# A change to a kernel

A Trainium2 kernel in raw Bass. Each change is traced through the code before it is run; then its result is given, and at the end why.

## The inputs

From the reference program:

~~~python
kernel_name = 'mk_gnn_resnorm_d4_gnn_r64_961fe4'
~~~

The reference program's inputs, by name, type and shape:

~~~text
x: float32 [50000, 256]
src: int32 [25000]
dst: int32 [25000]
edge_attr_64: float32 [25000, 64]
edge_weight: float32 [25000]
L0_gnn_W: float32 [512, 256]
L0_gnn_b: float32 [256]
L1_gnn_W: float32 [256, 256]
L1_gnn_A: float32 [1, 576]
L2_gnn_ln6_g: float32 [256]
L2_gnn_ln6_b: float32 [256]
L2_gnn_W6: float32 [256, 256]
L2_gnn_b6: float32 [256]
L2_gnn_ln7_g: float32 [256]
L2_gnn_ln7_b: float32 [256]
L2_gnn_W7: float32 [256, 256]
L2_gnn_b7: float32 [256]
L2_gnn_Wp: float32 [256, 256]
L2_gnn_bp: float32 [256]
L3_gnn_W1: float32 [256, 256]
L3_gnn_att_src1: float32 [4, 64]
L3_gnn_att_dst1: float32 [4, 64]
L3_gnn_b1: float32 [256]
L3_gnn_W2: float32 [256, 256]
L3_gnn_att_src2: float32 [4, 64]
L3_gnn_att_dst2: float32 [4, 64]
L3_gnn_b2: float32 [256]
~~~

## The kernel

This version passes the check below. Parts that the changes do not touch are left out, as marked.

~~~python
from contextlib import ExitStack
import concourse.bass as bass
from concourse import mybir
F32 = mybir.dt.float32
BF16 = mybir.dt.bfloat16
I32 = mybir.dt.int32
ALU = mybir.AluOpType
ACT = mybir.ActivationFunctionType
AX = mybir.AxisListType
P = 128
D = 256
N = 50000
# ... lines 13 to 15 left out
HID = D // HEADS
CREDIT = 16
SLOTS = 4
GT = 2
# ... lines 20 to 30 left out
SCORES = 2 * HEADS
# ... lines 32 to 36 left out
LN_EPS = 1e-5
# ... lines 38 to 41 left out
        def sb(name, shape, dt=F32):
            return ctx.enter_context(nc.sbuf_tensor(name, shape, dt))
# ... lines 44 to 86 left out
        gcn_nodes(nc, g, last=False)
        edge_pass(nc, g, "gcn", g["h7"], 0)
        gcn_nodes(nc, g, last=True)
        edge_scores(nc, g, HEADS)
        edge_pass(nc, g, "gat", g["p1"], SCORES)
        gat_nodes(nc, g, last=False, out=None)
        edge_scores(nc, g, HEADS)
        edge_pass(nc, g, "gat", g["p2"], SCORES)
        gat_nodes(nc, g, last=True, out=out)
# ... lines 96 to 110 left out
    def sb(self, name, shape, dt=F32):
        return self.ctx.enter_context(self.nc.sbuf_tensor(name + self.tag, shape, dt))
# ... lines 113 to 118 left out
def chain(eng, sem):
    n = [0]
    def link(ins):
        n[0] += 1
        ins.then_inc(sem, 1)
# ... lines 124 to 127 left out
def weights(nc, a, g):
    with Phase(nc) as ph:
# ... lines 130 to 136 left out
        bias = ph.sb("bias", [1, 2, D])
# ... lines 138 to 142 left out
        loaded, zeroed, done, transposed, vecs = (ph.sem(n) for n in ("loaded", "zeroed", "done", "transposed", "vecs"))
        moved, split = ph.sem("moved"), ph.sem("split")
        names = (("w1", "L1_gnn_W", "w1T"), ("w6", "L2_gnn_W6", "w6T"), ("w7", "L2_gnn_W7", "w7T"), ("wp", "L2_gnn_Wp", "wpT"))
        loads = [0]
        with nc.Block() as block:
# ... lines 148 to 186 left out
            def _(pe):
                pe.wait_ge(zeroed, 3)
                pe.wait_ge(loaded, 16 * loads[0])
# ... lines 190 to 206 left out
            def _(dve):
# ... lines 208 to 213 left out
                dve.wait_ge(loaded, 16 * loads[0])
# ... lines 215 to 218 left out
                for k in range(2):
                    for c in range(2):
                        last = dve.tensor_scalar(brow[:, k, c, :], brow[:, k, c, :], lncol[:, 2 + k, c:c + 1], None, ALU.mult)
                link(last)
                for w, base in ((g["g1w"], 0), (g["g2w"], 2)):
                    for k in range(2):
                        for c in range(2):
                            last = dve.tensor_tensor(prod[:, c, base + k, :], w[:, c, 0:D], att[:, base + k, :], ALU.mult)
                link(last)
                for w, base in ((g["g1w"], 0), (g["g2w"], 2)):
                    for k in range(2):
                        for c in range(2):
                            last = dve.tensor_reduce(w[:, c, D + k * HEADS:D + (k + 1) * HEADS],
                                                     prod[:, c, base + k, :].rearrange("p (h c) -> p h c", h=HEADS),
                                                     AX.X, ALU.add)
                link(last)
                link(dve.tensor_copy(parts[:, :, 0, :], bias[:]))
                link(dve.tensor_tensor(rest[:, :, 0, :], bias[:], parts[:, :, 0, :], ALU.subtract))
                link(dve.tensor_copy(parts[:, :, 1, :], rest[:, :, 0, :]))
                link(dve.tensor_tensor(rest[:, :, 1, :], rest[:, :, 0, :], parts[:, :, 1, :], ALU.subtract))
# ... lines 239 to 246 left out
                for k, (c, w) in enumerate((("c6", "w6T"), ("c7", "w7T"))):
                    dve.tensor_copy(g[c][:], pb[:, k, :])
                    for i in range(2):
                        last = dve.tensor_scalar(g[w][:, i, :], g[w][:, i, :], lncol[:, k, i:i + 1], None, ALU.mult)
                link(last)
def edge_tables(nc, a, g):
    full = E // (2 * P)
    tail = E - full * 2 * P
    with Phase(nc) as ph:
# ... lines 256 to 259 left out
        before = ph.sb("before", [EROWS, 2], I32)
# ... lines 261 to 283 left out
        (ready, loaded, done, turned, filled, idxed, told, read, ptrs, attrd, bases) = (
            ph.sem(n) for n in ("ready", "loaded", "done", "turned", "filled", "idxed", "told", "read",
                                "ptrs", "attrd", "bases"))
# ... lines 287 to 291 left out
        with nc.Block() as block:
# ... lines 293 to 370 left out
            def _(dve):
# ... lines 372 to 396 left out
                for h in range(2):
                    s = slice(h * P, (h + 1) * P)
                    dve.tensor_tensor_scan(rank[:, s], ones[:, s], tstart[:, s], -1.0, ALU.mult, ALU.add)
                dve.tensor_scalar(g["startR"][:], first[:], -BIG, None, ALU.mult)
                dve.tensor_scalar(g["endR"][:], lastf[:], -BIG, None, ALU.mult)
                dve.tensor_reduce(anyone[:, 0:1], first[:], AX.X, ALU.max)
                link(dve.tensor_reduce(anyone[:, 1:2], lastf[:], AX.X, ALU.max))
                for k in range(2):
                    dve.tensor_scalar(anyf[:, k, :], ones[:, 0:SCORES], anyone[:, k:k + 1], -BIG, ALU.mult, ALU.mult)
                dve.tensor_scalar(anyf[:, 2, :], ones[:, 0:SCORES], anyone[:, 0:1], 1.0, ALU.not_equal, ALU.mult)
                dve.tensor_scalar(g["insideR"][:], first[:], -1.0, 1.0, ALU.mult, ALU.add)
                heads = first[:].rearrange("q (h i) -> q h i", h=2)[:, :, 0]
                dve.tensor_scalar(cont[:], heads, -1.0, 1.0, ALU.mult, ALU.add)
                link(dve.tensor_copy(node0[:], rows["dst"][:].rearrange("q (h i) -> q h i", h=2)[:, :, 0]))
                link(dve.tensor_tensor(rep[:], beforef[:], node0[:], ALU.not_equal))
                link(dve.tensor_tensor(rep[:], rep[:], cont[:], ALU.mult))
                link(dve.tensor_scalar(key[:], node0[:], 1.0, None, ALU.add))
                link(dve.tensor_tensor(key[:], key[:], cont[:], ALU.mult))
                link(dve.tensor_scalar(key[:], key[:], -1.0, None, ALU.add))
                for h in range(2):
                    dve.tensor_scalar(diag[:, h, :], g["ident"][0:EROWS, 0:EROWS], key[:, h:h + 1], None, ALU.mult)
                link(dve.tensor_scalar(beforef[:], rep[:], -float(FAR), float(FAR), ALU.mult, ALU.add))
                link(dve.tensor_tensor(beforef[:], beforef[:], node0[:], ALU.add))
# ... lines 420 to 430 left out
                link(dve.tensor_scalar(rowf[:], g["first"][:], -float(FAR), float(FAR), ALU.mult, ALU.add))
                link(dve.tensor_tensor(rowf[:], rowf[:], g["dst"][:, 0:ETILES], ALU.add))
                link(dve.tensor_copy(fdst[:], rowf[:]))
                dve.wait_ge(bases, 2)
                link(dve.tensor_tensor(rowf[:], tbase[:], g["rank"][:], ALU.add))
# ... lines 436 to 451 left out
                for h in range(2):
                    for o in range(2):
                        last = dve.tensor_scalar(g["same"][:, h, o, :], prow[0:EROWS, o, 0:EROWS], key[:, h:h + 1],
                                                 cont[:, h:h + 1], ALU.is_equal, ALU.mult)
                link(last)
                for k in range(4):
# ... lines 458 to 460 left out
                    link(dve.tensor_tensor(t[:], t[:], spread(aerow[:].rearrange("p (a c) -> p a c", a=1), [P, q4, EDIM]), ALU.mult))
                    dve.tensor_reduce(g["ee"][:, k * q4:(k + 1) * q4], t[:], AX.X, ALU.add).then_inc(attrd, 1)
# ... lines 463 to 471 left out
def edge_pass(nc, g, kind, table, beside):
    last_row, width = table.shape[0] - 1, table.shape[1]
    slots = 2 * HALF
    with Phase(nc) as ph:
# ... lines 476 to 484 left out
        (cleared, idx_ready, hot_ready, multiplied, copied, none_ready, none_stored) = (
            ph.sem(n) for n in ("cleared", "idx_ready", "hot_ready", "multiplied", "copied", "none_ready", "none_stored"))
        out = g["pieces"][0:EPAD, :].rearrange("(t r) c -> r t c", r=P)
        with nc.Block() as block:
# ... lines 489 to 500 left out
            def _(dve):
# ... lines 502 to 508 left out
                with dve.Fori(0, EITER) as i:
                    for h in range(2):
                        for j in range(h * HALF, (h + 1) * HALF):
# ... lines 512 to 514 left out
                            if kind in ("attention", "gcn"):
                                w = g["exs"][:, t, 0] if kind == "attention" else g["ew"][:, t]
                                ins = dve.tensor_scalar(onehot[:, j, :], g["iota"][:], rank, w, ALU.is_equal, ALU.mult)
                            else:
                                if kind == "gat" and j % HALF == 0:
                                    dve.wait_ge(gathered[h], (i + 1) * HALF * 16)
                                if kind == "gat":
                                    row = rows[:, j, 0:D].rearrange("p (h c) -> p h c", h=HEADS)
                                    ex = g["exs"][:, t, :].rearrange("p a h -> p (a h)").unsqueeze(2)
                                    dve.tensor_tensor(row, row, ex.to_broadcast([P, HEADS, HID]), ALU.mult)
# ... lines 525 to 527 left out
                                ins = dve.tensor_scalar(onehot[:, j, :], g["iota"][:], rank, None, ALU.is_equal)
                            ins.then_inc(hot_ready, 1)
# ... lines 530 to 534 left out
            def _(pe):
                pe.sem_inc(multiplied, slots)
                with pe.Fori(0, EITER) as i:
                    for j in range(slots):
# ... lines 539 to 541 left out
                        pe.wait_ge(copied, i * slots + j + 1)
                        pe.matmul(acc[j % 2][:], onehot[:, j, :], rows[:, j, :], start=True, stop=True).then_inc(multiplied, 1)
            @block.scalar
            def _(act):
                act.sem_inc(copied, 2)
                with act.Fori(0, EITER) as i:
                    for h in range(2):
                        act.wait_ge(stored[h], (i + 1) * 16)
                        for j in range(h * HALF, (h + 1) * HALF):
                            act.wait_ge(multiplied, (i + 1) * slots + j + 1)
                            act.activation(sums[:, h, j - h * HALF, :], acc[j % 2][:], ACT.Copy).then_inc(copied, 1)
            @block.sync
            def _(sp):
# ... lines 555 to 558 left out
                with sp.Fori(0, EITER) as i:
                    for h in range(2):
                        sp.wait_ge(copied, i * slots + (h + 1) * HALF + 2)
# ... lines 562 to 566 left out
def merge_pieces(nc, g):
    with Phase(nc) as ph:
# ... lines 569 to 572 left out
        with nc.Block() as block:
# ... lines 574 to 595 left out
            def _(dve):
                dve.memset(target[:], 0.0).then_inc(cleared, 1)
                dve.wait_ge(got, 32)
                for o in range(2):
                    dve.wait_ge(summed, o + 1)
                    dve.tensor_tensor(target[:, o, :], target[:, o, :], sums[o][0:EROWS, :], ALU.add).then_inc(added, 1)
def edge_scores(nc, g, heads):
    slots = 2 * HALF
    gat = heads > 1
    with Phase(nc) as ph:
# ... lines 606 to 632 left out
        idx_ready, done, scored, turned, exped, loaded, spread, spread_turned = (
            ph.sem(n) for n in ("idx_ready", "done", "scored", "turned", "exped", "loaded", "spread", "spread_turned"))
        with nc.Block() as block:
# ... lines 636 to 649 left out
            def _(dve):
# ... lines 651 to 655 left out
                def spreads(start):
                    for n, c in enumerate(columns):
                        last = dve.tensor_tensor_scan(dstR[:, n, :], g["insideR"][:], firstR[:, :, c],
                                                      0.0 if start is None else start[:, n:n + 1], ALU.mult, ALU.add)
# ... lines 660 to 664 left out
                dve.tensor_tensor_scan(dcarry[:, 1:EROWS + 1], g["insiderow"][0:ncols, :], drow[:], 0.0,
                                       ALU.mult, ALU.add).then_inc(spread, 1)
# ... lines 667 to 680 left out
                for h in range(heads):
                    last = dve.tensor_tensor(score[:, h, :], srcs[:, :, h], dsts[:, ncols - heads + h, :], ALU.add)
                link(last)
                if gat:
                    link(dve.tensor_tensor(selfs[:], dsts[:, 0:HEADS, :], dsts[:, HEADS:SCORES, :], ALU.add))
                    link(dve.scalar_tensor_tensor(selfs[:], selfs[:], 0.2, selfs[:], ALU.mult, ALU.max))
                else:
                    link(dve.tensor_tensor(score[:, 0, :], score[:, 0, :], g["ee"][:], ALU.add))
                dve.scalar_tensor_tensor(score[:], score[:], 0.2, score[:], ALU.mult, ALU.max).then_inc(scored, 1)
# ... lines 690 to 693 left out
                def scans(start):
                    for h in range(heads):
                        dve.tensor_tensor_scan(fwd[:, h, :], g["startR"][:], scoreR[:, h, :],
                                               -BIG if start is None else start[:, 0, h:h + 1], ALU.add, ALU.max)
                        last = dve.tensor_tensor_scan(bwd[:, h, ::-1], g["endR"][:, ::-1], scoreR[:, h, ::-1],
                                                      -BIG if start is None else start[:, 1, h:h + 1], ALU.add, ALU.max)
# ... lines 700 to 705 left out
                dve.tensor_tensor_scan(carryrow[0:heads, 0, 1:EROWS + 1], g["startrow"][0:heads, :], endrow[0:heads, 0, :],
                                       -BIG, ALU.add, ALU.max)
                rev = slice(EROWS - 1, None, -1)
                dve.tensor_tensor_scan(carryrow[0:heads, 1, rev], g["endrow"][0:heads, ::-1], endrow[0:heads, 1, ::-1],
                                       -BIG, ALU.add, ALU.max).then_inc(scored, 1)
# ... lines 711 to 719 left out
                if gat:
                    link(dve.tensor_tensor(most[:], most[:], selfs[:], ALU.max))
                    dve.tensor_tensor(selfs[:], selfs[:], most[:], ALU.subtract)
                dve.tensor_tensor(score[:], score[:], most[:], ALU.subtract).then_inc(scored, 1)
                dve.wait_ge(exped, 1)
                if gat:
                    for h in range(heads):
                        last = dve.tensor_tensor(selfs[:, h, :], selfs[:, h, :], g["first"][:], ALU.mult)
                    link(last)
                    for h in range(heads):
                        dve.tensor_copy(g["exd"][:, :, HEADS + h], selfs[:, h, :])
                        dve.tensor_tensor(g["exd"][:, :, h], selfs[:, h, :], score[:, h, :], ALU.add)
# ... lines 732 to 773 left out
class Steps:
    def __init__(self, eng, sem):
        self.eng, self.sem, self.base, self.n = eng, sem, 0, 0
    def mark(self, ins):
        self.n += 1
        ins.then_inc(self.sem, 1)
# ... lines 780 to 782 left out
    def link(self, ins):
        self.wait(self.mark(ins))
def in_turn(eng, stages, steps=None, links=0):
    last = max(lag for lag, _ in stages)
    fill = -(-last // SLOTS)
    def step(i, r):
        running = []
        for lag, f in stages:
            if not isinstance(i, int) or 0 <= i * SLOTS + r - lag < NGROUPS:
                running.append(f(i * SLOTS + (r - lag), (r - lag) % SLOTS, i + ((r - lag) // SLOTS + 1)))
        running = [f for f in running if f is not None]
        while running:
            running = [f for f in running if next(f, StopIteration) is not StopIteration]
    for i in range(fill):
        for r in range(SLOTS):
            step(i, r)
    with eng.Fori(fill, NITER) as i:
        if steps:
            before = steps.n
            steps.base, steps.n = before + (i - fill) * (SLOTS * links), 0
        for r in range(SLOTS):
            step(i, r)
        if steps:
            assert steps.n == SLOTS * links, steps.n
    if steps:
        steps.base, steps.n = before + (NITER - fill) * (SLOTS * links), 0
    for r in range(last):
        step(NITER, r)
class Nodes:
    def __init__(self, nc, ph, g, loads, stores, signals):
        self.nc, self.ph, self.g = nc, ph, g
        self.in_bufs = {k: ph.sb(k, [P, SLOTS, GT, table.shape[1]]) for k, table, *_ in loads}
        self.loads, self.stores = loads, stores
        self.pieces = ph.sb("cb", [P, SLOTS, GT, CW])
        self.idx = ph.sb("idxs", [P, SLOTS * GT], I32)
        self.loaded = {k: [ph.sem(f"loaded_{k}{s}") for s in range(SLOTS)] for k, *_ in loads}
        self.got = [ph.sem(f"got{s}") for s in range(SLOTS)]
        self.stored = {k: [ph.sem(f"stored_{k}{s}") for s in range(SLOTS)] for k, *_ in stores}
# ... lines 821 to 826 left out
        self.sig = {k: ph.sem(k) for k in signals}
    def start(self, eng, *signals):
        for k in signals:
            eng.sem_inc(self.sig[k], CREDIT)
    def done(self, ins, signal):
        ins.then_inc(self.sig[signal], 1)
    def need(self, eng, signal, n, back=0):
        eng.wait_ge(self.sig[signal], n + (1 + CREDIT - back))
# ... lines 835 to 840 left out
    def gathers(self, pool):
        def f(n, s, turn):
            pool.wait_ge(self.idx_ready, n + 1)
            carry_wait(pool, self.passed)
            for j in range(GT):
                pool.indirect_dma_start(self.pieces[:, s, j, :], None, self.g["pieces"],
                                        bass.IndirectOffsetOnAxis(self.idx[:, s * GT + j:s * GT + j + 1], 0),
                                        bounds_check=EPAD, oob_is_err=False).then_inc(self.got[s], 16)
        return f
    def scatters(self, pool, sc):
# ... lines 851 to 854 left out
        def scatter(n, s, turn):
# ... lines 856 to 858 left out
            for j in range(GT):
                pool.indirect_dma_start(self.g["firsts"], bass.IndirectOffsetOnAxis(self.slots[:, s * GT + j:s * GT + j + 1], 0),
                                        sc[:, s, j, :], None, bounds_check=EPAD - 1,
# ... lines 862 to 865 left out
    def gather(self, pool, sc=None, lag=0):
        if sc is None:
            in_turn(pool, [(0, self.gathers(pool))])
            return
        for k in range(SLOTS * GT):
            c = (16 + k) * SCORES
            pool.dma_start(self.g["credit"][:, c:c + SCORES], self.g["zero"][:]).then_inc(self.scattered[k // GT], 16)
        indices, scatter = self.scatters(pool, sc)
        in_turn(pool, [(lag, scatter), (0, self.gathers(pool)), (lag - 1, indices)])
        for s in range(SLOTS):
            pool.wait_ge(self.scattered[s], (NITER + 1) * 16 * GT)
# ... lines 877 to 881 left out
    def start_stores(self, sp):
        c = 0
        for k, *_ in self.stores:
# ... lines 885 to 887 left out
    def traffic(self, sp):
        self.start_stores(sp)
        def load(k, table, free):
            def f(n, s, turn):
                self.need(sp, free, n, back=SLOTS)
# ... lines 893 to 899 left out
        moves = [(lag + 1, load(k, table, free)) for k, table, free, lag in self.loads]
        moves += [(lag + SLOTS + 1, store(*x)) for *x, lag in self.stores]
        in_turn(sp, moves)
        for k, *_ in self.stores:
# ... lines 904 to 922 left out
def times(pe, bank, xT, w, lo, hi, first=True, last=True):
    for j in range(GT):
        for c in range(2):
            ins = pe.matmul(bank[:, j, 0:hi - lo], xT[:, (c * GT + j) * P:(c * GT + j + 1) * P], w[:, c, lo:hi],
                            start=first and c == 0, stop=last and c == 1)
    return ins
def carry_wait(eng, sem):
    eng.sem_inc(sem, 1)
def stats(dve, steps, y, st, mv, n, signal):
    for j in range(GT):
        last = dve.bn_stats(st[:, j, :], y[:, j, :])
    mark = steps.mark(last)
    yield
    steps.wait(mark)
    carry_wait(dve, n.passed_v)
    for j in range(GT):
        last = dve.bn_aggr(mv[:, j, :], st[:, j, :])
    n.done(last, signal)
def normalise(dve, steps, out, y, mv, std, rstd, done):
    mark = steps.mark(dve.reciprocal(rstd, std))
    yield
    steps.wait(mark)
    for j in range(GT):
        last = dve.tensor_scalar(out[:, j, :], y[:, j, :], mv[:, j, 0:1], rstd[:, j:j + 1], ALU.subtract, ALU.mult)
    done(last)
def scaled(dve, steps, n, h, mv, std, small, dis):
    mark = steps.mark(dve.reciprocal(small[:, 0], std))
    dve.tensor_copy(h[:, :, D], dis)
    yield
    steps.wait(mark)
    mark = steps.mark(dve.tensor_tensor(small[:, 1], small[:, 0], dis, ALU.mult))
    yield
    steps.wait(mark)
    n.done(dve.scalar_tensor_tensor(small[:, 2], mv[:, :, 0], -1.0, small[:, 1], ALU.mult, ALU.mult), "z")
def sage_nodes(nc, g, x):
    with Phase(nc) as ph:
        x1 = ph.sb("x1", [P, SLOTS, GT, D])
        sc = ph.sb("sc", [P, SLOTS, GT, SCORES])
        n = Nodes(nc, ph, g, [("x", x, "sum", 4)], [("x1", g["x1"], x1, "x1", 6), ("sc", g["scores"], sc, "out", 6)],
                  ("mean", "turned", "copied", "product", "relu", "squares", "norm", "y", "std", "x1", "out", "inv", "sum"))
# ... lines 963 to 969 left out
        inv, std, rstd = (ph.sb(k, [P, SLOTS, GT]) for k in ("inv", "std", "rstd"))
        st = ph.sb("st", [P, SLOTS, GT, 6])
        mv = ph.sb("mv", [P, SLOTS, GT, 2])
# ... lines 973 to 975 left out
        with nc.Block() as block:
# ... lines 977 to 980 left out
            def _(pool):
                n.gather(pool, sc, 6 + SLOTS + 1)
            @block.tensor
            def _(pe):
                n.start(pe, "turned", "product")
                def transposes(m, s, k):
                    n.need_load(pe, "x", k, s)
                    n.need(pe, "copied", m, back=2)
# ... lines 989 to 991 left out
                def products(m, s, k):
                    n.need(pe, "copied", m)
                    n.need(pe, "relu", m, back=2)
# ... lines 995 to 1001 left out
                in_turn(pe, [(1, transposes), (2, products)])
            @block.scalar
            def _(act):
                n.start(act, "mean", "copied", "relu", "squares", "norm", "std")
                def means(m, s, k):
                    n.need(act, "inv", m)
                    n.need(act, "turned", m, back=SLOTS)
# ... lines 1009 to 1011 left out
                def copies(m, s, k):
                    n.need(act, "turned", m)
                    n.need(act, "product", m, back=SLOTS)
                    act.activation(xT[:, s, :], px[s % 2][:], ACT.Copy)
                    n.done(act.activation(mT[:, s, :], pm[s % 2][:], ACT.Copy), "copied")
                def relus(m, s, k):
                    n.need(act, "product", m)
                    n.need(act, "x1", m, back=SLOTS)
# ... lines 1020 to 1025 left out
                    n.done(act.activation(norm[:, s, :], sq[:, s, :], ACT.Sqrt), "norm")
                def stds(m, s, k):
                    n.need(act, "y", m)
                    n.need(act, "out", m, back=SLOTS)
                    n.done(act.activation(std[:, s, :], mv[:, s, :, 1], ACT.Sqrt, bias=g["eps"][:]), "std")
                in_turn(act, [(1, copies), (3, relus), (5, stds), (0, means)])
            @block.vector
            def _(dve):
                n.start(dve, "inv", "sum", "y", "x1", "out")
                n.first_indices(dve)
                dve.memset(sc[:], 0.0)
                steps = Steps(dve, n.step)
                def invs(m, s, k):
                    n.need_pieces(dve, k, s)
                    n.need(dve, "mean", m, back=SLOTS)
                    mark = steps.mark(dve.tensor_scalar(small[:, s, 0, :], cb[:, s, :, D], 1.0, None, ALU.max))
                    dve.tensor_scalar(g["dis"][:, bass.ds(m * GT, GT)], cb[:, s, :, D + 1], 1.0, None, ALU.add)
                    yield
# ... lines 1044 to 1048 left out
                def ys(m, s, k):
# ... lines 1050 to 1052 left out
                    yield
                    steps.wait(mark)
                    mark = steps.mark(dve.reciprocal(inv[:, s, :], small[:, s, 2, :]))
                    yield
                    steps.wait(mark)
                    for j in range(GT):
                        last = dve.scalar_tensor_tensor(y[:, s, j, :], relu[:, s, j, :], inv[:, s, j:j + 1], xb[:, s, j, :], ALU.mult, ALU.add)
                    n.done(last, "sum")
                    yield
                    n.need(dve, "sum", m)
                    yield from stats(dve, steps, y[:, s], st[:, s], mv[:, s], n, "y")
                def outs(m, s, k):
                    n.need(dve, "std", m)
                    n.need_stored(dve, "x1", k, s)
                    n.need_stored(dve, "sc", k, s)
                    n.need_scattered(dve, k, s)
                    yield from normalise(dve, steps, x1[:, s], y[:, s], mv[:, s], std[:, s, :], rstd[:, s],
                                         lambda ins: n.done(ins, "x1"))
                    yield
                    n.need(dve, "x1", m)
                    for j in range(GT):
                        for c, v in enumerate(("vsrc", "vdst")):
                            last = dve.tensor_tensor_reduce(junk[:, s, j, c, :], x1[:, s, j, :], g[v][:], 1.0, 0.0, ALU.mult, ALU.add,
                                                            sc[:, s, j, c * HEADS:c * HEADS + 1])
                    n.done(last, "out")
                in_turn(dve, [(4, ys), (6, outs), (1, indices), (0, invs)], steps, links=5)
    with Phase(nc) as ph:
        root, made = ph.sem("root"), ph.sem("made")
        with nc.Block() as block:
            @block.scalar
            def _(act):
                act.activation(g["dis"][:], g["dis"][:], ACT.Sqrt).then_inc(root, 1)
# ... lines 1085 to 1089 left out
def attention_nodes(nc, g):
    with Phase(nc) as ph:
        x2, h = ph.sb("x2", [P, SLOTS, GT, D]), ph.sb("h", [P, SLOTS, GT, CW])
        n = Nodes(nc, ph, g, [("x", g["x1"], "sum", 2)], [("x2", g["x2"], x2, "y2", 4), ("h", g["h6"], h, "out", 7)],
                  ("turned", "copied", "product", "sum", "y", "std", "x2", "y2", "std2", "z", "out"))
# ... lines 1095 to 1099 left out
        std, rstd = (ph.sb(k, [P, SLOTS, 2, GT]) for k in ("std", "rstd"))
        st = ph.sb("st", [P, SLOTS, GT, 6])
        mv = ph.sb("mv", [P, SLOTS, 2, GT, 2])
        pa = [ph.ps(f"pa{k}", [P, 2 * GT * P]) for k in range(2)]
        po = [ph.ps(f"po{k}", [P, GT, D]) for k in range(2)]
        with nc.Block() as block:
# ... lines 1106 to 1109 left out
            def _(pool):
                n.gather(pool)
            @block.tensor
            def _(pe):
                n.start(pe, "turned", "product")
                def transposes(m, s, k):
                    n.need_pieces(pe, k, s)
                    n.need(pe, "copied", m, back=2)
                    n.done(turn(pe, pa[s % 2], cb[:, s], g["ident"]), "turned")
                def products(m, s, k):
                    n.need(pe, "copied", m)
                    n.need(pe, "sum", m, back=2)
                    n.done(times(pe, po[s % 2], aT[:, s], g["w1T"], 0, D), "product")
                in_turn(pe, [(0, transposes), (1, products)])
            @block.scalar
            def _(act):
                n.start(act, "copied", "std", "std2", "out")
                def copies(m, s, k):
                    n.need(act, "turned", m)
                    n.need(act, "product", m, back=SLOTS)
                    n.done(act.activation(aT[:, s, :], pa[s % 2][:], ACT.Copy), "copied")
                def stds(c, signal, before):
                    def f(m, s, k):
                        n.need(act, before, m)
                        n.need(act, "z", m, back=SLOTS)
                        n.done(act.activation(std[:, s, c, :], mv[:, s, c, :, 1], ACT.Sqrt, bias=g["eps"][:]), signal)
                    return f
                def scales(m, s, k):
                    n.need(act, "z", m)
                    n.need_stored(act, "h", k, s)
                    for j in range(GT):
                        last = act.activation(h[:, s, j, 0:D], x2[:, s, j, :], ACT.Identity,
                                              scale=coef[:, s, 1, j:j + 1], bias=coef[:, s, 2, j:j + 1])
                    n.done(last, "out")
                in_turn(act, [(0, copies), (3, stds(0, "std", "y")), (5, stds(1, "std2", "y2")), (7, scales)])
            @block.vector
            def _(dve):
                n.start(dve, "sum", "y", "x2", "y2", "z")
# ... lines 1148 to 1150 left out
                def invs(m, s, k):
                    n.need_pieces(dve, k, s)
                    mark = steps.mark(dve.tensor_scalar(small[:, s, 0, :], cb[:, s, :, D], 0.5, None, ALU.max))
                    yield
# ... lines 1155 to 1159 left out
                def ys(m, s, k):
                    n.need(dve, "product", m)
                    n.need_load(dve, "x", k, s)
                    for j in range(GT):
                        last = dve.scalar_tensor_tensor(y[:, s, j, :], po[s % 2][:, j, :], small[:, s, 1, j:j + 1], xb[:, s, j, :],
                                                        ALU.mult, ALU.add)
                    n.done(last, "sum")
                    yield
                    n.need(dve, "sum", m)
                    yield from stats(dve, steps, y[:, s], st[:, s], mv[:, s, 0], n, "y")
                def x2s(m, s, k):
                    n.need(dve, "std", m)
                    n.need_stored(dve, "x2", k, s)
                    n.need(dve, "out", m, back=SLOTS)
                    yield from normalise(dve, steps, x2[:, s], y[:, s], mv[:, s, 0], std[:, s, 0, :], rstd[:, s, 0],
                                         lambda ins: n.done(ins, "x2"))
                    yield
                    n.need(dve, "x2", m)
                    yield from stats(dve, steps, x2[:, s], st[:, s], mv[:, s, 1], n, "y2")
                def zs(m, s, k):
                    n.need(dve, "std2", m)
                    n.need(dve, "out", m, back=SLOTS)
                    n.need_stored(dve, "h", k, s)
                    yield from scaled(dve, steps, n, h[:, s], mv[:, s, 1], std[:, s, 1, :], coef[:, s],
                                      g["dis"][:, bass.ds(m * GT, GT)])
                in_turn(dve, [(6, zs), (4, x2s), (2, ys), (1, indices), (0, invs)], steps, links=7)
def gcn_nodes(nc, g, last):
    with Phase(nc) as ph:
        w, bias = (g["w7T"], g["b7"]) if last else (g["w6T"], g["b6"])
        shift = g["c7"] if last else g["c6"]
        o1, o2 = ph.sb("o1", [P, SLOTS, GT, D]), ph.sb("o2", [P, SLOTS, GT, D if last else CW])
        sc = ph.sb("sc", [P, SLOTS, GT, SCORES])
        if last:
            loads = [("h", g["h7"], "agg", 0), ("x", g["y6"], "y", 3), ("x2", g["x2"], "v", 6)]
            stores = [("o1", g["x3"], o1, "x3", 8), ("o2", g["p1"], o2, "out", 11), ("sc", g["scores"], sc, "out", 11)]
        else:
            loads = [("h", g["h6"], "agg", 0), ("x", g["x2"], "y", 3)]
            stores = [("o1", g["y6"], o1, "y", 3), ("o2", g["h7"], o2, "out", 6)]
        n = Nodes(nc, ph, g, loads, stores,
                  ("agg", "turned", "copied", "product", "y", "turned2", "copied2", "product2", "v", "std", "z", "x3",
# ... lines 1200 to 1202 left out
        t, add = (ph.sb(k, [P, SLOTS, GT, D]) for k in ("t", "add"))
# ... lines 1204 to 1209 left out
        std, rstd = (ph.sb(k, [P, SLOTS, GT]) for k in ("std", "rstd"))
        st = ph.sb("st", [P, SLOTS, GT, 6])
        mv = ph.sb("mv", [P, SLOTS, GT, 2])
# ... lines 1213 to 1215 left out
            py, po2, px = ph.ps("py", [P, 2 * GT * P]), ph.ps("po2", [P, GT, D]), ph.ps("px", [P, 2 * GT * P])
            po3 = ph.ps("po3", [P, GT, BANK])
        with nc.Block() as block:
# ... lines 1219 to 1222 left out
            def _(pool):
                n.gather(pool, *((sc, 11 + SLOTS + 1) if last else ()))
            @block.tensor
            def _(pe):
                n.start(pe, "turned", "product", "turned2", "product2", "turned3", "product3")
                def transposes(m, s, k):
                    n.need(pe, "copied", m, back=1)
                    n.need(pe, "agg", m)
                    n.done(turn(pe, pa, agg[:, s, :, 0:D], g["ident"]), "turned")
                def products(m, s, k):
                    n.need(pe, "copied", m)
                    n.need(pe, "y", m, back=2)
                    n.done(times(pe, po[s % 2], aT[:, s], w, 0, D), "product")
                def transposes2(m, s, k):
                    n.need(pe, "copied2", m, back=1)
                    n.need(pe, "y", m)
                    n.done(turn(pe, py, y[:, s], g["ident"]), "turned2")
                def products2(m, s, k):
                    n.need(pe, "copied2", m)
                    n.need(pe, "v", m, back=1)
                    for j in range(GT):
                        pe.matmul(po2[:, j, :], g["ones3"][:], g["bp"][:], start=True, stop=False)
                        for c in range(2):
                            ins = pe.matmul(po2[:, j, :], yT[:, s, (c * GT + j) * P:(c * GT + j + 1) * P], g["wpT"][:, c, :],
                                            start=False, stop=(c == 1))
                    n.done(ins, "product2")
                def transposes3(m, s, k):
                    n.need(pe, "copied3", m, back=1)
                    n.need(pe, "x3", m)
                    n.done(turn(pe, px, o1[:, s], g["ident"]), "turned3")
                def products3(m, s, k):
                    n.need(pe, "copied3", m)
                    n.need(pe, "out", m, back=1)
                    n.done(times(pe, po3, xT[:, s], g["g1w"], 0, CW), "product3")
                in_turn(pe, [(1, transposes), (2, products)] +
                        ([(4, transposes2), (5, products2), (9, transposes3), (10, products3)] if last else []))
            @block.scalar
            def _(act):
                n.start(act, "copied", "copied2", "copied3", "std", "out")
                def copies(m, s, k):
                    n.need(act, "turned", m)
                    n.need(act, "product", m, back=SLOTS)
                    n.done(act.activation(aT[:, s, :], pa[:], ACT.Copy), "copied")
                def copies2(m, s, k):
                    n.need(act, "turned2", m)
                    n.need(act, "product2", m, back=SLOTS)
                    n.done(act.activation(yT[:, s, :], py[:], ACT.Copy), "copied2")
                def copies3(m, s, k):
                    n.need(act, "turned3", m)
                    n.need(act, "product3", m, back=SLOTS)
                    n.done(act.activation(xT[:, s, :], px[:], ACT.Copy), "copied3")
                def stds(m, s, k):
                    n.need(act, "v" if last else "y", m)
                    n.need(act, "x3" if last else "z", m, back=SLOTS)
                    n.done(act.activation(std[:, s, :], mv[:, s, :, 1], ACT.Sqrt, bias=g["eps"][:]), "std")
                def scales(m, s, k):
                    n.need(act, "z", m)
                    n.need_stored(act, "o2", k, s)
                    for j in range(GT):
                        ins = act.activation(o2[:, s, j, 0:D], y[:, s, j, :], ACT.Identity,
                                             scale=coef[:, s, 1, j:j + 1], bias=coef[:, s, 2, j:j + 1])
                    n.done(ins, "out")
                def rows(m, s, k):
                    n.need(act, "product3", m)
                    n.need_stored(act, "o2", k, s)
                    n.need_stored(act, "sc", k, s)
                    n.need_scattered(act, k, s)
                    act.activation(o2[:, s], po3[:, :, 0:D], ACT.Copy)
                    n.done(act.activation(sc[:, s], po3[:, :, D:CW], ACT.Copy), "out")
                if last:
                    in_turn(act, [(1, copies), (11, rows), (4, copies2), (7, stds), (9, copies3)])
                else:
                    in_turn(act, [(1, copies), (4, stds), (6, scales)])
            @block.vector
            def _(dve):
                n.start(dve, "agg", "y", "v", "z", "x3")
                n.first_indices(dve)
                if not last:
                    dve.memset(o2[:], 0.0)
                steps = Steps(dve, n.step)
                def aggs(m, s, k):
                    n.need_pieces(dve, k, s)
                    n.need_load(dve, "h", k, s)
                    n.need(dve, "turned", m, back=SLOTS)
                    n.done(dve.tensor_tensor(agg[:, s], cb[:, s], hb[:, s], ALU.add), "agg")
                    n.next_indices(dve, m, s)
                    yield
                    n.need(dve, "agg", m)
                    mark = steps.mark(dve.tensor_tensor(share[:, s, :], agg[:, s, :, D], g["dis"][:, bass.ds(m * GT, GT)], ALU.mult))
                    yield
                    steps.wait(mark)
                    for j in range(GT):
                        ins = dve.scalar_tensor_tensor(add[:, s, j, :], shift[:], share[:, s, j:j + 1], bias[:], ALU.mult, ALU.add)
                    steps.mark(ins)
                def ys(m, s, k):
                    n.need(dve, "product", m)
                    n.need_load(dve, "x", k, s)
                    if last:
                        n.need(dve, "turned2", m, back=SLOTS)
                    else:
                        n.need_stored(dve, "o1", k, s)
                        n.need(dve, "out", m, back=SLOTS)
                    for j in range(GT):
                        ins = dve.scalar_tensor_tensor(t[:, s, j, :], po[s % 2][:, j, :], g["dis"][:, bass.ds(m * GT + j, 1)],
                                                       add[:, s, j, :], ALU.mult, ALU.add)
                    mark = steps.mark(ins)
                    yield
                    steps.wait(mark)
                    ins = dve.scalar_tensor_tensor(y[:, s], t[:, s], 0.0, xb[:, s], ALU.max, ALU.add)
                    if last:
                        n.done(ins, "y")
                    else:
                        mark = steps.mark(ins)
                        yield
                        steps.wait(mark)
                        yield from stats(dve, steps, y[:, s], st[:, s], mv[:, s], n, "y")
                def zs(m, s, k):
                    n.need(dve, "std", m)
                    n.need(dve, "out", m, back=SLOTS)
                    n.need_stored(dve, "o2", k, s)
                    yield from scaled(dve, steps, n, o2[:, s], mv[:, s], std[:, s, :], coef[:, s],
                                      g["dis"][:, bass.ds(m * GT, GT)])
                def vs(m, s, k):
                    n.need(dve, "product2", m)
                    n.need_load(dve, "x2", k, s)
                    mark = steps.mark(dve.tensor_tensor(z[:, s], po2[:], n.in_bufs["x2"][:, s], ALU.add))
                    yield
                    steps.wait(mark)
                    yield from stats(dve, steps, z[:, s], st[:, s], mv[:, s], n, "v")
                def x3s(m, s, k):
                    n.need(dve, "std", m)
                    n.need_stored(dve, "o1", k, s)
                    n.need(dve, "turned3", m, back=SLOTS)
                    yield from normalise(dve, steps, o1[:, s], z[:, s], mv[:, s], std[:, s, :], rstd[:, s],
                                         lambda ins: n.done(ins, "x3"))
                if last:
                    in_turn(dve, [(8, x3s), (6, vs), (3, ys), (0, aggs)], steps, links=6)
                else:
                    in_turn(dve, [(5, zs), (3, ys), (0, aggs)], steps, links=7)
def gat_nodes(nc, g, last, out):
    with Phase(nc) as ph:
        bias = g["gb2"] if last else g["gb1"]
# ... lines 1365 to 1371 stand in the diff
                  ("low", "ex", "v", "sum", "turned", "copied", "product", "y", "std", "out", "shared", "biased"))
        pb, cb = n.in_bufs["p"], n.pieces
        rden = ph.sb("rden", [P, SLOTS, GT, HEADS])
        y = ph.sb("y", [P, SLOTS, GT, D])
        u, low, v = (ph.sb(k, [P, SLOTS, GT, D]) for k in ("u", "low", "v"))
        if last:
# ... lines 1378 to 1384 stand in the diff
        po = [ph.ps(f"po{k}", [P, GT, BANK]) for k in range(2)]
        minus_ready = ph.sem("minus_ready")
        def heads(x):
            return x.rearrange("p j (h c) -> p j h c", h=HEADS)
        def per_head(x):
            return x.unsqueeze(3).to_broadcast([P, GT, HEADS, HID])
        with nc.Block() as block:
            @block.sync
            def _(sp):
# ... lines 1394 to 1400 stand in the diff
                if not last:
                    def transposes(m, s, k):
                        n.need(pe, "copied", m, back=2)
                        n.need(pe, "v", m)
                        n.done(turn(pe, pv[s % 2], v[:, s], g["ident"]), "turned")
                    def products(m, s, k):
                        n.need(pe, "copied", m)
                        n.need(pe, "out", m, back=2)
                        n.done(times(pe, po[s % 2], vT[:, s], g["g2w"], 0, CW), "product")
# ... lines 1410 to 1416 stand in the diff
                if last:
                    n.start(act, "shared")
                def shares(m, s, k):
                    n.need(act, "low", m)
                    n.need(act, "biased", m, back=SLOTS)
                    for j in range(GT):
                        for h in range(HEADS):
                            ins = act.activation(low[:, s, j, h * HID:(h + 1) * HID], u[:, s, j, h * HID:(h + 1) * HID],
                                                 ACT.Copy, scale=rden[:, s, j, h:h + 1])
                    n.done(ins, "shared")
                def elus(m, s, k):
                    n.need(act, "biased", m)
                    n.need(act, "sum", m, back=SLOTS)
                    act.activation(v[:, s], biased[:, s], ACT.Exp)
                    n.done(act.activation(above[:, s], biased[:, s], ACT.Relu), "ex")
                def exps(m, s, k):
                    n.need(act, "low", m)
                    n.done(act.activation(low[:, s], low[:, s], ACT.Exp), "ex")
                def copies(m, s, k):
                    n.need(act, "turned", m)
                    n.need(act, "product", m, back=SLOTS)
                    n.done(act.activation(vT[:, s, :], pv[s % 2][:], ACT.Identity, bias=minus[:]), "copied")
                def rows(m, s, k):
                    n.need(act, "product", m)
                    n.need_stored(act, "o", k, s)
                    n.need_stored(act, "sc", k, s)
# ... lines 1443 to 1454 stand in the diff
            def _(dve):
                n.start(dve, "low", "v", "sum", "y")
                if last:
                    n.start(dve, "out", "biased")
                dve.memset(minus[:], -1.0).then_inc(minus_ready, 1)
                n.first_indices(dve)
                steps = Steps(dve, n.step)
                def lows(m, s, k):
                    n.need_pieces(dve, k, s)
                    n.need_load(dve, "p", k, s)
                    if last:
                        n.need(dve, "shared", m, back=SLOTS)
                    dve.reciprocal(rden[:, s], cb[:, s, :, D:D + HEADS])
                    mark = steps.mark(dve.tensor_tensor(heads(u[:, s]), heads(pb[:, s]), per_head(cb[:, s, :, D + HEADS:CW]), ALU.mult))
                    yield
                    steps.wait(mark)
                    ins = dve.tensor_tensor(u[:, s], u[:, s], cb[:, s, :, 0:D], ALU.add)
                    if last:
                        n.done(ins, "low")
                        n.next_indices(dve, m, s)
                        return
                    mark = steps.mark(ins)
                    n.next_indices(dve, m, s)
                    yield
                    steps.wait(mark)
                    mark = steps.mark(dve.tensor_tensor(heads(u[:, s]), heads(u[:, s]), per_head(rden[:, s]), ALU.mult))
                    yield
                    steps.wait(mark)
                    mark = steps.mark(dve.tensor_tensor(u[:, s], u[:, s], bias[:], ALU.add))
                    yield
                    steps.wait(mark)
                    n.done(dve.tensor_scalar(low[:, s], u[:, s], 0.0, None, ALU.min), "low")
                def biases(m, s, k):
                    n.need(dve, "shared", m)
                    n.need(dve, "ex", m, back=SLOTS)
                    n.done(dve.tensor_tensor(biased[:, s], low[:, s], bias[:], ALU.add), "biased")
                def vs(m, s, k):
                    n.need(dve, "ex", m)
                    n.need(dve, "turned", m, back=SLOTS)
                    n.done(dve.scalar_tensor_tensor(v[:, s], u[:, s], 0.0, low[:, s], ALU.max, ALU.add), "v")
                def ys(m, s, k):
                    n.need(dve, "ex", m)
                    n.need_load(dve, "x3", k, s)
                    mark = steps.mark(dve.scalar_tensor_tensor(y[:, s], v[:, s], 1.0, above[:, s], ALU.min, ALU.add))
                    yield
                    steps.wait(mark)
                    n.done(dve.scalar_tensor_tensor(y[:, s], y[:, s], -1.0, n.in_bufs["x3"][:, s], ALU.add, ALU.add), "sum")
                    yield
                    n.need(dve, "sum", m)
                    yield from stats(dve, steps, y[:, s], st[:, s], mv[:, s], n, "y")
# ... lines 1505 to 1514 stand in the diff
        "L2_gnn_ln6_b", "L2_gnn_W6", "L2_gnn_b6", "L2_gnn_ln7_g", "L2_gnn_ln7_b", "L2_gnn_W7", "L2_gnn_b7", "L2_gnn_Wp",
        "L2_gnn_bp", "L3_gnn_W1", "L3_gnn_att_src1", "L3_gnn_att_dst1", "L3_gnn_b1", "L3_gnn_W2", "L3_gnn_att_src2",
        "L3_gnn_att_dst2", "L3_gnn_b2"]
_OUTS = [((50000, 256), "float32")]
def kernel(**inputs):
    import numpy as _np
    import concourse.bacc as _bacc
    from concourse import mybir as _mybir
    from concourse.bass_utils import run_bass_kernel_spmd as _run
    nc = _bacc.Bacc("TRN2", target_bir_lowering=False, num_devices=1)
    arrays, args = {}, {}
    for name in _INS:
        a = _np.ascontiguousarray(inputs[name])
        arrays[f"in_{name}_dram"] = a
        args[name] = nc.dram_tensor(f"in_{name}_dram", a.shape, _mybir.dt.from_np(a.dtype), kind="ExternalInput").ap()
    shape, dtype = _OUTS[0]
    out = nc.dram_tensor("out_0_dram", shape, _mybir.dt.from_np(_np.dtype(dtype)), kind="ExternalOutput").ap()
    build(nc, args, out)
    r = _run(nc, [arrays], core_ids=[0])
    return r.results[0]["out_0_dram"]
~~~

## The check

Each version is built for the chip and then run in the instruction-level simulator with its race detector on. The run must end, and the outputs must be finite and agree with the reference within bounds. A version can fail by a data race, a semaphore race, a deadlock, NaN or inf, wrong values, a read of memory that it has not written, or a refusal by the build. The simulator fills memory that was never written with NaN and refuses most reads of bytes that still belong to an earlier tile.

## Change 1, to the kernel above

~~~diff
--- before.py
+++ after.py
@@ -1365,7 +1365,7 @@
         o = ph.sb("o", [P, SLOTS, GT, D])
         sc = ph.sb("sc", [P, SLOTS, GT, SCORES])
         if last:
-            loads, stores = [("p", g["p2"], "low", 0), ("x3", g["x3"], "sum", 4)], [("o", out, o, "out", 6)]
+            loads, stores = [("p", g["p2"], "low", 0), ("x3", g["x3"], "sum", 5)], [("o", out, o, "out", 7)]
         else:
             loads, stores = [("p", g["p1"], "low", 0)], [("o", g["p2"], o, "out", 5), ("sc", g["scores"], sc, "out", 5)]
         n = Nodes(nc, ph, g, loads, stores,
@@ -1378,7 +1378,7 @@
             biased, above = (ph.sb(k, [P, SLOTS, GT, D]) for k in ("biased", "above"))
         vT = ph.sb("vT", [P, SLOTS, 2 * GT * P])
         minus = ph.sb("minus", [P, 1])
-        std, rstd = (ph.sb(k, [P, SLOTS, GT]) for k in ("std", "rstd"))
+        rstd = ph.sb("rstd", [P, SLOTS, GT])
         st = ph.sb("st", [P, SLOTS, GT, 6])
         mv = ph.sb("mv", [P, SLOTS, GT, 2])
         pv = [ph.ps(f"pv{k}", [P, 2 * GT * P]) for k in range(2)]
@@ -1394,7 +1394,15 @@
                 n.traffic(sp)
             @block.gpsimd
             def _(pool):
-                n.gather(pool, *(() if last else (sc, 5 + SLOTS + 1)))
+                if not last:
+                    n.gather(pool, sc, 5 + SLOTS + 1)
+                    return
+                n.start(pool, "std")
+                def rstds(m, s, k):
+                    n.need(pool, "y", m)
+                    n.need(pool, "out", m, back=SLOTS)
+                    n.done(pool.tensor_scalar(rstd[:, s], mv[:, s, :, 1], LN_EPS, -0.5, ALU.add, ALU.pow), "std")
+                in_turn(pool, [(5 + SLOTS, rstds), (0, n.gathers(pool))])
             @block.tensor
             def _(pe):
                 n.start(pe, "turned", "product")
@@ -1410,7 +1418,7 @@
                     in_turn(pe, [(3, transposes), (4, products)])
             @block.scalar
             def _(act):
-                n.start(act, "ex", "copied", "std")
+                n.start(act, "ex", "copied")
                 if not last:
                     n.start(act, "out")
                     act.wait_ge(minus_ready, 1)
@@ -1443,12 +1451,8 @@
                     n.need_scattered(act, k, s)
                     act.activation(o[:, s], po[s % 2][:, :, 0:D], ACT.Copy)
                     n.done(act.activation(sc[:, s], po[s % 2][:, :, D:CW], ACT.Copy), "out")
-                def stds(m, s, k):
-                    n.need(act, "y", m)
-                    n.need(act, "out", m, back=SLOTS)
-                    n.done(act.activation(std[:, s, :], mv[:, s, :, 1], ACT.Sqrt, bias=g["eps"][:]), "std")
                 if last:
-                    in_turn(act, [(5, stds), (3, elus), (1, shares)])
+                    in_turn(act, [(4, elus), (2, shares)])
                 else:
                     in_turn(act, [(3, copies), (5, rows), (1, exps)])
             @block.vector
@@ -1505,10 +1509,12 @@
                 def outs(m, s, k):
                     n.need(dve, "std", m)
                     n.need_stored(dve, "o", k, s)
-                    yield from normalise(dve, steps, o[:, s], y[:, s], mv[:, s], std[:, s, :], rstd[:, s],
-                                         lambda ins: n.done(ins, "out"))
+                    for j in range(GT):
+                        ins = dve.tensor_scalar(o[:, s, j, :], y[:, s, j, :], mv[:, s, j, 0:1], rstd[:, s, j:j + 1],
+                                                ALU.subtract, ALU.mult)
+                    n.done(ins, "out")
                 if last:
-                    in_turn(dve, [(6, outs), (4, ys), (2, biases), (0, lows)], steps, links=4)
+                    in_turn(dve, [(7, outs), (5, ys), (3, biases), (0, lows)], steps, links=3)
                 else:
                     in_turn(dve, [(2, vs), (0, lows)], steps, links=4)
 _INS = ["x", "src", "dst", "edge_attr_64", "edge_weight", "L0_gnn_W", "L0_gnn_b", "L1_gnn_W", "L1_gnn_A", "L2_gnn_ln6_g",
~~~

### Trace

1. The hunks in order.
 - Hunk 1, `last` only: x3 load lag 4→5, store of `o` lag 6→7.
 - Hunk 2 drops the buffer `std`; `rstd` stays as [P, 4, 2].
 - Hunk 3, `last` only: Pool no longer calls `n.gather(pool)`. It adds 16 to `std`, then runs `rstds` at lag 9 and `n.gathers` at lag 0. The non-last branch keeps `n.gather(pool, sc, 10)`.
 - Hunk 4 removes ScalarE's start of `std`.
 - Hunk 5 removes `stds`; `elus` moves 3→4 and `shares` 1→2.
 - Hunk 6: `outs` multiplies by `rstd` directly, with no reciprocal and no yield.
 - Hunk 7: VectorE lags become 7, 5, 3, 0, and `links` 4→3.

2. Lags in SP. Moves become p at lag 1, x3 at 6, store at 7+4+1=12, so fill is 3 (previously 11, also 3). At SP step 16 it loads p(15), which needs low(11) from VectorE step 11. It loads x3(10), which needs sum(6), from `ys` at step 11. It stores o(4), which needs out(4) from step 11. VectorE step 15 wants p(15), x3(10) and the store of o(4) before writing o(8). So VectorE step u waits on SP step u+1, and that waits on VectorE step u-4. No cycle arises there.

3. Names. Does anything still use `std`? The two printed users were `stds` and the `normalise` call, and both are gone. `rows`, `exps`, `copies` and `elus` do not name it. The `"std"` entry in the signal list remains, so `n.sig["std"]` exists. In the non-last phase it now has neither increments nor waits, since its only waiter is `outs`, which runs only under `if last`. `LN_EPS = 1e-5` is at module level.

4. Pool's bypass of `gather`. With `sc is None`, that function ran `in_turn(pool, [(0, self.gathers(pool))])` and returned, so no tail wait is lost. In the new call `last`=9 and fill=ceil(9/4)=3. Steps 0–11 are unrolled, with gathers 0–11 and `rstds` 0–2; the loop then starts at i=3 with r=0: `rstds(3)` and gathers(12). NITER comes from left-out lines; 50000/256 rounded up to fours suggests 196 groups and NITER 49. The epilogue has 9 steps at i=NITER: gathers fail the `< NGROUPS` test, and `rstds` 187–195 run. Each group is done once. Slots are (r-9)%4: group 3 at r=0 gives slot 3, which is right.

5. Can Pool's waits close a cycle with VectorE? Pool step t first does `rstds(t-9)`, waiting for y(t-9) from VectorE step t-4, and out(t-13), from step t-6. It then gathers t, whose `idx_ready` is n+1. Indices for t come from `next_indices` in `lows(t-4)`, VectorE step t-4 (its body is left out; the first four come from `first_indices`). In the other direction, VectorE step u does `outs(u-7)`, needing std(u-7) from Pool step u+2, which needs VectorE step u-2. `lows(u)` needs pieces u from Pool step u.
 Numbers: VectorE step 7 runs `outs(0)` and waits for Pool step 9. Pool step 9 runs `rstds(0)` on y(0) from VectorE step 5; Pool steps 6–8 gather on indices from steps 2–4. All precede step 7. A middle trip, VectorE step 100, needs Pool step 102, which needs VectorE 98. In the tail, VectorE step 202 needs `rstds(195)` at Pool step 204, which needs VectorE step 200. The dependence always goes backward.

6. ScalarE against VectorE. ScalarE step t: `elus(t-4)` needs biased(t-4), VectorE step t-1, and sum(t-8), step t-3. `shares(t-2)` needs low(t-2), step t-2, and biased(t-6), step t-3. VectorE step u: `biases(u-3)` needs shared(u-3), ScalarE step u-1, and ex(u-7), step u-3. `ys(u-5)` needs ex(u-5), ScalarE step u-1. `lows(u)` needs shared(u-4), step u-2. Hence VectorE u → ScalarE u-1 → VectorE u-2.

7. Does `outs` still work in `in_turn` as a plain function? It returns None, and `running = [f for f in running if f is not None]` drops it. It runs while the list is built, before the generators of `ys` and `lows`, so its wait on std precedes that step's other work; step 5 used exactly that position.

8. Link count. `lows` in the last phase marks once, `ys` marks once and `stats` marks once. `biases` and `outs` mark nothing. That is 3 per step, 12 per trip, matching `SLOTS * links`.

9. Semaphore values. `std` gets 16 from Pool's start and 1 per `rstds`; `need(dve, "std", m)` waits for m+17, satisfied only after m+1 completions. A single engine increments it in ascending m. Pool's wait on `y` is m+17, with 16 from VectorE's start and one per `stats`; on `out` it is m+13, with VectorE starting `out` under `if last`. For m=0, 13 is met by credit.

10. Data hazards on `mv` and `rstd`. `mv[:, s]` is written by `bn_aggr`, and `n.done(last, "y")` sits on the later aggregate. Pool reads after y(m). `outs(m)` reads `mv` and `rstd` after std(m), which also covers VectorE's own aggregate through y→Pool. Overwriting `mv` slot s for m+4 happens at VectorE step m+9, after `outs(m)` at m+7, and `outs(m)` waited for Pool's read. `rstd` slot s is rewritten for m+4 after `n.need(pool, "out", m, back=SLOTS)`, that is after out(m). `y` slot s likewise is rewritten two steps after `outs(m)` read it.

11. Buffers touched by shifted stages. `low` is rewritten by `shares(m)` after biased(m-4), its only reader; `u` and `rden` by `lows(m)` after shared(m-4); `biased` after ex(m-4); `v` and `above` after sum(m-4). `o` keeps `need_stored`. Each guard is a counted wait, so a changed lag leaves it intact.

12. Legality of `pool.tensor_scalar(rstd[:, s], mv[:, s, :, 1], LN_EPS, -0.5, ALU.add, ALU.pow)`. Both operands are fp32 in SBUF, with shapes [128,2] and [128,2] at step 2, so the ban on GpSimd touching PSUM is not met. Two immediates are used. The Trainium skill does not say whether `pow` is accepted on this engine; that remains open. Numerically (var+1e-5)^-0.5 equals the old reciprocal of a square root, and a non-negative variance keeps the base positive, so no NaN. Pool core k reads and writes only its own partitions, so the GPSIMD page's warning about cores reading each other's output is not met. Its neighbours on the queue are gathers, which touch `pieces` and `idx` only.

13. Weighing. No hazard or cycle was found: lags move consistently, links match, and each new cross-engine access has a counted wait. The riskiest new access is Pool's overwrite of `rstd`, closed by `n.need(pool, "out", m, back=SLOTS)`. The remaining doubt is a build refusal of `pow` on Pool. The version is expected to pass.

Verdict before the run: it passes the check (chance of passing: 86 in 100).

### Result

The version was refused by the build.

~~~text
AssertionError: tensor_scalar on nc.gpsimd: op0=add and op1=pow must each be one of bypass, add, subtract, mult, max, min, is_equal, is_gt, is_ge, is_le, is_lt, the Pool engine's TENSOR_SCALAR op set (neuron-cc: NCC_IXCG966 "Instruction engine check failed (Pool)"; a bit-vector op pair is a Vector-engine-only form there, NCC_IBIR766). not_equal and the bit-vector ops run on nc.vector.tensor_scalar; divide, pow, mod and abs_max on neither engine's tensor_scalar
  line 1405, in _: in_turn(pool, [(5 + SLOTS, rstds), (0, n.gathers(pool))])
  line 798, in in_turn: step(i, r)
  line 792, in step: running.append(f(i * SLOTS + (r - lag), (r - lag) % SLOTS, i + ((r - lag) // SLOTS + 1)))
  line 1404, in rstds: n.done(pool.tensor_scalar(rstd[:, s], mv[:, s, :, 1], LN_EPS, -0.5, ALU.add, ALU.pow), "std")
~~~

## Trying a fix

Step 12 left exactly this question open. The message refuses `pool.tensor_scalar` with op1=pow and allows pow on neither engine's tensor_scalar, so moving `rstds` to VectorE would not help. The printed lines hold no other `ALU.pow`. A repair must form (var + eps)^-0.5 without Sqrt. ScalarE's Ln, then Exp with scale -0.5, does.

~~~diff
--- before.py
+++ after.py
@@ -1395,13 +1395,5 @@
             @block.gpsimd
             def _(pool):
-                if not last:
-                    n.gather(pool, sc, 5 + SLOTS + 1)
-                    return
-                n.start(pool, "std")
-                def rstds(m, s, k):
-                    n.need(pool, "y", m)
-                    n.need(pool, "out", m, back=SLOTS)
-                    n.done(pool.tensor_scalar(rstd[:, s], mv[:, s, :, 1], LN_EPS, -0.5, ALU.add, ALU.pow), "std")
-                in_turn(pool, [(5 + SLOTS, rstds), (0, n.gathers(pool))])
+                n.gather(pool, *(() if last else (sc, 5 + SLOTS + 1)))
             @block.tensor
             def _(pe):
@@ -1419,5 +1411,5 @@
             @block.scalar
             def _(act):
-                n.start(act, "ex", "copied")
+                n.start(act, "ex", "copied", "std")
                 if not last:
                     n.start(act, "out")
@@ -1452,6 +1444,12 @@
                     act.activation(o[:, s], po[s % 2][:, :, 0:D], ACT.Copy)
                     n.done(act.activation(sc[:, s], po[s % 2][:, :, D:CW], ACT.Copy), "out")
+                def rstds(m, s, k):
+                    n.need(act, "y", m)
+                    n.need(act, "out", m, back=SLOTS)
+                    n.done(act.activation(rstd[:, s, :], mv[:, s, :, 1], ACT.Ln, bias=g["eps"][:]), "copied")
+                    n.need(act, "copied", m)
+                    n.done(act.activation(rstd[:, s, :], rstd[:, s, :], ACT.Exp, scale=-0.5), "std")
                 if last:
-                    in_turn(act, [(4, elus), (2, shares)])
+                    in_turn(act, [(6, rstds), (4, elus), (2, shares)])
                 else:
                     in_turn(act, [(3, copies), (5, rows), (1, exps)])
~~~

No pow remains, and `outs` still multiplies by `rstd` directly. Signal `copied`, otherwise idle when `last`, orders Exp after Ln. At lag 6 ScalarE step t needs `y` from VectorE step t-1, and VectorE step u needs ScalarE step u-1, so no cycle forms. The three links stay. The main risks are the accuracy or acceptance of Ln and a fault that the early refusal hid; both look small. Chance of passing: 87 in 100.

The patched version passed the check.

The run confirms that the build accepts the patched version and that its outputs agree with the reference; it was not run on a chip. The patch cures the fault, since no printed line uses `pow`. It gives up the placement on Pool, and `rstds` is ScalarE work again, now two activations a group; the lags and `links=3` stay. "without Sqrt" asks too much: the message bars `pow` only, so `ACT.Sqrt` with `dve.reciprocal` is another place to mend.

## Why change 1 failed

The deciding rule comes from the build's message: both ops of a `tensor_scalar` on `nc.gpsimd` must be in its listed set, which holds `add` but not `pow`. The assertion fires as the builder issues `rstds(0)`, in the unrolled fill at i=2, r=1. Before the change, a ScalarE `ACT.Sqrt` followed by `dve.reciprocal` formed the inverse root, so no `tensor_scalar` needed `pow`.

On a chip. The build refuses this version, so no program exists and nothing reaches a chip.

The trace in hindsight. Step 12 named the risk, yet step 13 still forecast a pass. The operands' memory, dtype and shape were checked, but the op itself had no evidence behind it. The printed code gave a hint: its layer norms take their inverse root by `ACT.Sqrt` and `dve.reciprocal`, and no printed `tensor_scalar` of the passing version uses `pow`.

Step 1 also miscounts: the diff has six hunks, and what it calls hunks 6 and 7 are one. The counts of `links`, lags and credits agree with the code. The patched version ran with the shifted lags of the loads, the store, ScalarE and VectorE and with `links=3`. Pool's `rstds`, and so its orderings in steps 4, 5, 9 and 10, never ran.

To carry over. When a change puts arithmetic into a `tensor_scalar` on Pool or VectorE, check each ALU op against the set that the instruction accepts on that engine, as well as operand memory and shape; the message bars `pow` on both. An op that no passing line uses there, such as `pow`, is an unclosed risk to weigh in the forecast.
